# A change to a kernel

A Trainium2 kernel in raw Bass. Each change is traced through the code before it is run; then its result is given, and at the end why.

## The inputs

From the reference program:

~~~python
kernel_name = 'mk_lm_tower_d2_tok_ids1024_r4_1f61da'
~~~

The reference program's inputs, by name, type and shape:

~~~text
x: int32 [8, 256]
L0_tok_head_weight_proj: float32 [256, 256]
L0_tok_head_weight: float32 [256, 5002]
L0_tok_tail_weight_proj_0: float32 [256, 64]
L0_tok_tail_weight_0: float32 [64, 15000]
L0_tok_tail_weight_proj_1: float32 [256, 16]
L0_tok_tail_weight_1: float32 [16, 30000]
L0_attn_Wq: float32 [4, 256, 256]
L0_attn_bq: float32 [4, 256]
L0_attn_Wk: float32 [4, 256, 256]
L0_attn_bk: float32 [4, 256]
L0_attn_Wv: float32 [4, 256, 256]
L0_attn_bv: float32 [4, 256]
L0_attn_Wo: float32 [4, 256, 256]
L0_attn_bo: float32 [4, 256]
L0_attn_ln1_s: float32 [4, 256]
L0_attn_ln1_b: float32 [4, 256]
L0_attn_W1: float32 [4, 256, 1024]
L0_attn_b1: float32 [4, 1024]
L0_attn_W2: float32 [4, 1024, 256]
L0_attn_b2: float32 [4, 256]
L0_attn_ln2_s: float32 [4, 256]
L0_attn_ln2_b: float32 [4, 256]
L0_ffn_Ws1: float32 [256, 128]
L0_ffn_Ws2: float32 [128, 256]
L0_ffn_W1: float32 [8, 256, 128]
L0_ffn_W2: float32 [8, 128, 256]
L0_ffn_Wr: float32 [256, 8]
L1_attn_Wq: float32 [16, 16, 16]
L1_attn_Wp: float32 [256, 256]
L1_attn_bp: float32 [256]
L1_ffn_gate_weight: float32 [64, 256]
L1_ffn_e_bias: float32 [64]
L1_ffn_w1: float32 [64, 128, 256]
L1_ffn_w2: float32 [64, 256, 128]
L1_ffn_w3: float32 [64, 128, 256]
L1_ffn_shared_gate: float32 [256, 256]
L1_ffn_shared_up: float32 [256, 256]
L1_ffn_shared_down: float32 [256, 256]
~~~

## The kernel

This version passes the check below. Parts that the changes do not touch are left out, as marked.

~~~python
import numpy as np
import concourse.bass as bass
from concourse import mybir
from contextlib import ExitStack
F32 = mybir.dt.float32
BF16 = mybir.dt.bfloat16
I32 = mybir.dt.int32
U32 = mybir.dt.uint32
ALU = mybir.AluOpType
ACT = mybir.ActivationFunctionType
AX = mybir.AxisListType
P = 128
T = 2048
D = 256
KD = D // P
NT = T // P
CH = 512
NC = T // CH
TPC = CH // P
SEQ = 256
# ... lines 21 to 23 left out
EW = sum(EMB)
# ... lines 25 to 34 left out
    def __init__(self, eng, sem, base=0):
        self.eng, self.sem, self.base, self.n = eng, sem, base, 0
# ... lines 37 to 40 left out
def make_identity(nc, ident, made, eng):
    eng.memset(ident[:, :], 0.0).then_inc(made, 1)
    eng.wait_ge(made, 1)
    eng.affine_select(out=ident[:, :], in_=ident[:, :], compare_op=ALU.not_equal, fill=1.0,
                      base=0, pattern=[[-1, P]], channel_multiplier=1).then_inc(made, 1)
# ... lines 46 to 49 left out
        last = dve.bn_stats(stats[:, j, :], src[:, j, :])
# ... lines 51 to 53 left out
        last = dve.bn_aggr(mv[:, j, :], stats[:, j, :])
# ... lines 55 to 58 left out
        last = dve.tensor_scalar(dst[:, j, :], src[:, j, :], mv[:, j, 0:1], rstd[:, j:j + 1],
                                 ALU.subtract, ALU.mult)
    return last
def embed_phase(nc, ctx0, g, a):
    ctx = ExitStack()
    with nc.cleanup_on_exit(), ctx:
        def sb(name, shape, dt=F32):
            return ctx.enter_context(nc.sbuf_tensor(name, shape, dt))
        def pb(name, shape, dt=F32):
            return ctx.enter_context(nc.psum_tensor(name, shape, dt))
        def sem(name):
            return nc.alloc_semaphore(name)
        ids = sb("e_ids", [P, NT], I32)
        idx = sb("e_idx", [P, 3, NT], I32)
        rows = sb("e_rows", [P, NT, EW])
        proj = sb("e_proj", [P, 3, D])
        rowsT = sb("e_rowsT", [P, 2, 3, P])
        stats = sb("e_stats", [P, TPC, 6])
# ... lines 77 to 92 left out
        s_y = sem("e_projected")
        s_h = sem("e_h_ready")
# ... lines 95 to 103 left out
        ident, h, XT = g["ident"], g["h"], g["XT"]
# ... lines 105 to 211 left out
        last = dve.bn_aggr(mv[:, t, :], stats[:, t, :])
# ... lines 213 to 221 left out
ITEMS = BLOCKS * NC
RING = 4
PER_STEP = 3 * KD + KF + KD + KD
# ... lines 225 to 235 left out
def blocks_phase(nc, ctx0, g, a):
    ctx = ExitStack()
    with nc.cleanup_on_exit(), ctx:
        def sb(name, shape, dt=F32):
            return ctx.enter_context(nc.sbuf_tensor(name, shape, dt))
        def pb(name, shape, dt=F32):
            return ctx.enter_context(nc.psum_tensor(name, shape, dt))
        def sem(name):
            return nc.alloc_semaphore(name)
        ident, XT = g["ident"], g["XT"]
# ... lines 246 to 273 left out
        stats = sb("b_stats", [P, TPC, 6])
# ... lines 275 to 282 left out
        pR = [pb(f"b_pR{i}", [P, CH]) for i in range(KD)]
# ... lines 284 to 296 left out
        s_h = sem("b_h_ready")
# ... lines 298 to 342 left out
        def _(pe):
            def body(s, l):
# ... lines 345 to 347 left out
                at = NC * PER_STEP * l
# ... lines 349 to 427 left out
        def _(act):
# ... lines 429 to 431 left out
            def body(s, l):
# ... lines 433 to 435 left out
                at = NC * PER_STEP * l
# ... lines 437 to 511 left out
        def _(pool):
# ... lines 513 to 524 left out
            ROWS, SUMS = SLOTS // ITEMS, T // ITEMS
# ... lines 526 to 534 left out
        def _(dve):
# ... lines 536 to 538 left out
            def body(s, l):
# ... lines 540 to 604 left out
def shared0_phase(nc, ctx0, g, a):
    ctx = ExitStack()
    with ctx:
        def sb(name, shape, dt=F32):
            return ctx.enter_context(nc.sbuf_tensor(name, shape, dt))
        def pb(name, shape, dt=F32):
            return ctx.enter_context(nc.psum_tensor(name, shape, dt))
        def sem(name):
            return ctx.enter_context(nc.semaphore(name))
        ident, h, XT, prob = g["ident"], g["h"], g["XT"], g["prob"]
# ... lines 615 to 617 left out
        stats = sb("f_stats", [P, NT, 6])
# ... lines 619 to 633 left out
        pR = [pb(f"f_pR{i}", [P, CH]) for i in range(KD)]
        pL = pb("f_pL", [P, 512])
        pH = pb("f_pH", [P, CH])
        pD = pb("f_pD", [P, TPC, D])
        s_w = sem("f_weights_loaded")
        s_mh = sem("f_mhalf_made")
        s_n = sem("f_rows_natural")
        s_nr = sem("f_rows_added")
# ... lines 642 to 657 left out
        s_c = sem("f_count_done")
# ... lines 659 to 665 left out
        def _(pe):
# ... lines 667 to 701 left out
            pe.matmul(pL[:, 0:1], g["ones"][:, :], most[:, :], start=True, stop=True).then_inc(s_c, 1)
        @block.scalar
        def _(act):
# ... lines 705 to 710 left out
            for c in range(NC):
# ... lines 712 to 714 left out
                act.activation(relu[:, :], pH[:, :], ACT.Relu).then_inc(s_re, 1)
# ... lines 716 to 726 left out
        def _(dve):
            chain = Chain(dve, s_dve)
            for c in range(NC):
                hc = h[:, c * TPC:(c + 1) * TPC, :]
                dve.wait_ge(s_n, c + 1)
                dve.tensor_tensor(hc, hc, (pN, pD)[c % 2][:, :, :], ALU.add).then_inc(s_nr, 1)
                dve.wait_ge(s_nr, c + 1)
# ... lines 734 to 737 left out
            for c in range(NC):
# ... lines 739 to 758 left out
                dve.tensor_tensor(hc, hc, pD[:, :, :], ALU.add).then_inc(s_ha, 1)
            dve.wait_ge(s_lr, NC)
            dve.tensor_reduce(most[:, :], prob[:, :, :], AX.XY, ALU.max).then_inc(s_mo, 1)
            dve.wait_ge(s_c, 1)
# ... lines 763 to 765 left out
def routed0_phase(nc, ctx0, g, a):
    ctx = ExitStack()
    with ctx:
        def sb(name, shape, dt=F32):
            return ctx.enter_context(nc.sbuf_tensor(name, shape, dt))
        def sem(name):
            return ctx.enter_context(nc.semaphore(name))
# ... lines 773 to 778 left out
        pH = ctx.enter_context(nc.psum_tensor("r_pH", [P, CH], F32))
        pD = ctx.enter_context(nc.psum_tensor("r_pD", [P, TPC, D], F32))
        s_w = sem("r_weights_loaded")
# ... lines 782 to 789 left out
        def _(sp):
            any_routed = sp.value_load(flag[0:1, 0:1], min_val=0, max_val=P)
            with sp.If(any_routed > 0):
                with sp.Fori(0, EXPERTS0) as e:
                    sp.wait_ge(s_d, NC * e + 1)
                    sp.dma_start(w1[:, :, :], a["w1r"][bass.ds(e, 1), :, :].rearrange("e (k p) n -> p (e k) n", p=P)).then_inc(s_w, 16)
                    sp.dma_start(w2[:, :], a["w2r"][bass.ds(e, 1), :, :].rearrange("e p n -> p (e n)")).then_inc(s_w, 16)
                sp.nop()
        @block.tensor
        def _(pe):
            any_routed = pe.value_load(flag[0:1, 0:1], min_val=0, max_val=P)
            with pe.If(any_routed > 0):
                pe.sem_inc(s_d, 1)
                with pe.Fori(0, EXPERTS0) as e:
                    pe.wait_ge(s_w, 32 * e + 32)
                    for c in range(NC):
                        for k in range(KD):
                            last = pe.matmul(pH[:, :], w1[:, k, :], XT[:, k, c * CH:(c + 1) * CH], start=(k == 0), stop=(k == KD - 1))
# ... lines 808 to 815 left out
        def _(act):
            any_routed = act.value_load(flag[0:1, 0:1], min_val=0, max_val=P)
            with act.If(any_routed > 0):
                with act.Fori(0, EXPERTS0) as e:
                    for c in range(NC):
                        act.wait_ge(s_h1, NC * e + c + 1)
                        act.activation(relu[:, :], pH[:, :], ACT.Relu).then_inc(s_re, 1)
                act.nop()
        @block.vector
        def _(dve):
            any_routed = dve.value_load(flag[0:1, 0:1], min_val=0, max_val=P)
            with dve.If(any_routed > 0):
                dve.sem_inc(s_ha, 1)
                with dve.Fori(0, EXPERTS0) as e:
                    dve.tensor_copy(pe_col[:, :], prob[:, :, bass.ds(e, 1)]).then_inc(s_pr, 1)
                    dve.wait_ge(s_pr, e + 1)
                    for c in range(NC):
                        dve.wait_ge(s_re, NC * e + c + 1)
                        dve.tensor_tensor(act2[:, :], relu[:, :], relu[:, :], ALU.mult).then_inc(s_sq, 1)
                        dve.wait_ge(s_d, NC * e + c + 2)
                        for j in range(TPC):
                            t = c * TPC + j
                            last = dve.scalar_tensor_tensor(h[:, t, :], pD[:, j, :], pe_col[:, t:t + 1], h[:, t, :],
                                                            ALU.mult, ALU.add)
                        last.then_inc(s_ha, 1)
                        dve.wait_ge(s_ha, NC * e + c + 2)
                dve.nop()
HEADS = 16
# ... lines 844 to 850 stand in the diff
ERING = 2 * QUAD
def queries_phase(nc, ctx0, g, a):
    ctx = ExitStack()
    with ctx:
        def sb(name, shape, dt=F32):
            return ctx.enter_context(nc.sbuf_tensor(name, shape, dt))
        def pb(name, shape, dt=F32):
            return ctx.enter_context(nc.psum_tensor(name, shape, dt))
        def sem(name):
            return ctx.enter_context(nc.semaphore(name))
        ident, h, qn = g["ident"], g["h"], g["qn"]
        wq = sb("q_wq", [P, 2, KD, P])
        stats = sb("q_stats", [P, NT, 6])
# ... lines 864 to 867 left out
        xn = sb("q_xn", [P, 2, TPC, D])
        xT = sb("q_xT", [P, 2, KD, CH])
        part = sb("q_part", [P, 2, SPLIT, KD, CH], BF16)
        rest = sb("q_rest", [P, KD, CH])
        pR = [pb(f"q_pR{i}", [P, CH]) for i in range(KD)]
        pQ = [pb(f"q_pQ{i}", [P, CH]) for i in range(KD)]
        pN = [pb(f"q_pN{i}", [P, 2, D]) for i in range(2)]
        s_w = sem("q_weights_loaded")
        s_c = sem("q_constants_made")
# ... lines 877 to 892 left out
        def _(sp):
            sp.dma_start(wq[:, :, :, :], a["wq1"].rearrange("i k p n -> p i k n")).then_inc(s_w, 16)
            for c in range(NC):
                sp.wait_ge(s_p3, c + 1)
                for i in range(SPLIT):
                    for k in range(KD):
                        sp.dma_start(g["qparts"][c * CH // SEQ:(c + 1) * CH // SEQ, k, i, :, :].rearrange("s p t -> p s t"),
                                     part[:, c % 2, i, k, :].rearrange("p (s t) -> p s t", t=SEQ)).then_inc(s_st[c % 2], 16)
            for i in range(2):
                sp.wait_ge(s_st[i], 16 * SPLIT * KD * NC // 2)
        @block.gpsimd
        def _(pool):
            pool.memset(mhalf[:, :], -0.5).then_inc(s_c, 1)
# ... lines 906 to 918 stand in the diff
            def xn_transposed(c):
                pe.wait_ge(s_xn, c + 1)
                if c:
                    pe.wait_ge(s_x, c)
                to_columns(pe, pR, xn[:, c % 2, :, :], ident).then_inc(s_r, 1)
            xn_transposed(0)
            for c in range(NC):
                pe.wait_ge(s_x, c + 1)
                if c:
                    pe.wait_ge(s_r1, c)
                for k in range(KD):
                    last = pe.matmul(pQ[k][:, :], wq[:, 0, k, :], xT[:, c % 2, k, :], start=True, stop=True)
                last.then_inc(s_q, 1)
# ... lines 932 to 941 left out
        def _(act):
            def x_copied(c):
# ... lines 944 to 946 left out
                for k in range(KD):
                    last = act.activation(xT[:, c % 2, k, :], pR[k][:, :], ACT.Copy)
                last.then_inc(s_x, 1)
            x_copied(0)
            for c in range(NC):
                act.wait_ge(s_q, c + 1)
                if c >= 2:
                    act.wait_ge(s_st[c % 2], 16 * SPLIT * KD * (c // 2))
# ... lines 955 to 958 left out
                act.activation(part[:, c % 2, 1, :, :], rest[:, :, :], ACT.Copy).then_inc(s_p2, 1)
# ... lines 960 to 962 left out
        def _(dve):
            chain = Chain(dve, s_dve)
            dve.tensor_copy(g["ident_b"][:, :], ident[:, :]).then_inc(s_dve, 1)
            chain.n += 1
            for t in range(NT):
                last = dve.bn_stats(stats[:, t, :], h[:, t, :])
            rows_scaled = normaliser(dve, chain, last, h, stats, mv, veps, 1e-5, s_ve, s_rs, rstd)
            rows_scaled(0, xn[:, 0, :, :]).then_inc(s_xn, 1)
            for c in range(NC):
# ... lines 972 to 978 left out
                for k in range(KD):
                    last = dve.tensor_tensor(rest[:, k, :], pQ[k][:, :], part[:, c % 2, 0, k, :], ALU.subtract)
                last.then_inc(s_r1, 1)
                dve.wait_ge(s_n, c + 1)
                for i in range(2):
                    last = dve.tensor_copy(qn[:, c * TPC + 2 * i:c * TPC + 2 * i + 2, :, :],
                                           pN[i][:, :, :].rearrange("p a (h d) -> p a h d", d=DH))
                last.then_inc(s_ne, 1)
                dve.wait_ge(s_p2, c + 1)
                dve.wait_ge(s_r1, c + 1)
                dve.tensor_tensor(part[:, c % 2, 2, :, :], rest[:, :, :], part[:, c % 2, 1, :, :], ALU.subtract).then_inc(s_p3, 1)
            dve.wait_ge(s_ne, NC)
def attention_phase(nc, ctx0, g, a):
    ctx = ExitStack()
    with ctx:
        def sb(name, shape, dt=F32):
            return ctx.enter_context(nc.sbuf_tensor(name, shape, dt))
        def pb(name, shape, dt=F32):
# ... lines 997 to 1015 stand in the diff
        y = sb("a_y", [P, NTS, D])
        yT = sb("a_yT", [P, KD, SEQ])
# ... lines 1018 to 1026 stand in the diff
        s_pk = [sem(f"a_packs{i}_loaded") for i in range(PACKS)]
        s_qs = sem("a_qs_ready")
        s_s = sem("a_scores_done")
        s_m = sem("a_max_ready")
        s_nr = sem("a_max_parts_ready")
        s_sp = sem("a_max_rest_ready")
        s_nt = sem("a_max_transposed")
        s_nte = sem("a_maxT_ready")
        s_b = sem("a_shifted_done")
        s_e = sem("a_exp_ready")
        s_o = sem("a_heads_done")
        s_ot = sem("a_quad_copied")
        s_r = sem("a_quad_transposed")
        s_rr = sem("a_sums_inverted")
        s_y = sem("a_y_ready")
        s_yt = sem("a_y_transposed")
# ... lines 1043 to 1078 stand in the diff
                for j in range(NTS):
                    last = pool.tensor_copy(qs[:, n % PACKS, j, :, 0:DH], qn[:, NTS * n + j, :, :])
# ... lines 1081 to 1119 stand in the diff
                    for part in range(QUAD):
                        hd = k * QUAD + part
# ... lines 1122 to 1222 stand in the diff
                dve.tensor_tensor(nrest[:, :, :], nmax[:, :, :], npart[:, :, 0:HEADS], ALU.subtract).then_inc(s_sp, 1)
                dve.wait_ge(s_sp, n + 1)
                dve.tensor_copy(npart[:, :, HEADS:2 * HEADS], nrest[:, :, :]).then_inc(s_nr, 1)
# ... lines 1226 to 1279 stand in the diff
CAP = 256
NG = 8
TG = 4
EPG = NEXP // NG
ROUTE_SCALE = 2.5
SLOTS = NEXP * CAP
XW = D + 1 + NEXP
SPE = CAP // P
KSTEP = 2
KSTEPS = TOPK // KSTEP
KS = 2
HID = 128
def router_phase(nc, ctx0, g, a):
    ctx = ExitStack()
    with ctx:
        def sb(name, shape, dt=F32):
            return ctx.enter_context(nc.sbuf_tensor(name, shape, dt))
        def pb(name, shape, dt=F32):
            return ctx.enter_context(nc.psum_tensor(name, shape, dt))
        def sem(name):
            return ctx.enter_context(nc.semaphore(name))
        ident, h, ones_b, before, xT = (g[n] for n in ("ident", "h", "ones_b", "before", "XT"))
# ... lines 1302 to 1304 left out
        sdown = sb("m_sdown", [P, KS, D])
# ... lines 1306 to 1337 left out
        slot = sb("m_slot", [P, TPC, NEXP])
# ... lines 1339 to 1349 left out
        pR = [pb(f"m_pR{i}", [P, CH]) for i in range(KD)]
# ... lines 1351 to 1353 left out
        pA = [pb(f"m_pA{i}", [P, CH]) for i in range(2 * KS)]
        s_w = sem("m_weights_loaded")
        s_c = sem("m_constants_made")
# ... lines 1357 to 1366 left out
        s_m = sem("m_mask_ready")
        s_p = sem("m_ranks_done")
# ... lines 1369 to 1378 left out
        s_h = sem("m_h_added")
        block = ctx.enter_context(nc.Block())
        @block.sync
        def _(sp):
            sp.dma_start(gate[:, :, :], a["gate"].rearrange("(k p) n -> p k n", p=P)).then_inc(s_w, 16)
            sp.dma_start(ebias[:, :], a["ebias"].rearrange("(o n) -> o n", o=1).to_broadcast([P, NEXP])).then_inc(s_w, 16)
            sp.dma_start(sgate[:, :, :], a["sgate"].rearrange("(k p) n -> p k n", p=P)).then_inc(s_w, 16)
            sp.dma_start(sup[:, :, :], a["sup"].rearrange("(k p) n -> p k n", p=P)).then_inc(s_w, 16)
            sp.dma_start(sdown[:, :, :], a["sdown"].rearrange("(k p) n -> p k n", p=P)).then_inc(s_w, 16)
            for l in range(NC):
                sp.wait_ge(s_h, l + 1)
# ... lines 1390 to 1393 left out
        def _(pool):
            pool.memset(mhalf[:, :], -0.5).then_inc(s_c, 1)
            pool.memset(ones_b[:, :], 1.0).then_inc(s_c, 1)
            pool.memset(before[:, :], 1.0).then_inc(s_c, 1)
            pool.memset(lower[:, :, :], 1.0).then_inc(s_c, 1)
            pool.wait_ge(s_c, 4)
            pool.affine_select(out=before[:, :], in_=before[:, :], compare_op=ALU.is_gt, fill=0.0, base=0,
                               pattern=[[1, P]], channel_multiplier=-1).then_inc(s_c, 1)
            pool.affine_select(out=lower[:, :, :], in_=lower[:, :, :], compare_op=ALU.is_gt, fill=0.0, base=0,
                               pattern=[[1, NG], [-1, NG]], channel_multiplier=0).then_inc(s_c, 1)
            pool.iota(first_i[:, :], [[CAP, NEXP]], base=1, channel_multiplier=0).then_inc(s_c, 1)
            pool.iota(tok_i[:, :], [[P, NT]], base=0, channel_multiplier=1).then_inc(s_c, 1)
# ... lines 1406 to 1503 left out
        def _(dve):
# ... lines 1505 to 1581 left out
            def shared_added(l):
                dve.wait_ge(s_d, l + 1)
                for i in range(2):
                    rows = h[:, l * TPC + 2 * i:l * TPC + 2 * i + 2, :]
# ... lines 1586 to 1615 left out
RINGX = 4
# ... lines 1617 to 1628 left out
def experts_phase(nc, ctx0, g, a):
    ctx = ExitStack()
    with ctx:
        def sb(name, shape, dt=F32):
            return ctx.enter_context(nc.sbuf_tensor(name, shape, dt))
        def pb(name, shape, dt=F32):
            return ctx.enter_context(nc.psum_tensor(name, shape, dt))
        def sem(name):
            return ctx.enter_context(nc.semaphore(name))
        ident, taken, ones_b, before = g["ident"], g["taken"], g["ones_b"], g["before"]
# ... lines 1639 to 1648 left out
        sel = sb("x_sel", [P, P])
        count = sb("x_count", [1, 1])
# ... lines 1651 to 1653 left out
        both = sb("x_both", [1, 1])
# ... lines 1655 to 1657 left out
        rows = sb("x_rows", [P, RINGX, SPE, XW])
# ... lines 1659 to 1670 left out
        s_c = sem("x_chosen_counted")
# ... lines 1672 to 1680 left out
        s_o = sem("x_sums_joined")
# ... lines 1682 to 1688 left out
        s_y = sem("x_down_done")
# ... lines 1690 to 1695 left out
        def _(sp):
            chosen = load_chosen(sp)
            def load(i, u, used=None):
                e = sp.value_load(erow[0:1, 0, u], min_val=0, max_val=NEXP - 1)
                at = sp.value_load(erow[0:1, 1, u], min_val=0, max_val=NEXP)
# ... lines 1701 to 1727 left out
        def _(pool):
            pool.iota(unit_i[:, :], [[1, P]], base=0, channel_multiplier=0).then_inc(s_i, 1)
            pool.iota(expert_i[:, :], [[0, P]], base=0, channel_multiplier=1).then_inc(s_i, 1)
# ... lines 1731 to 1739 left out
            def body(s, l):
                if 2 <= s:
                    e = s - 2
                    pool.wait_ge(s_ye, RINGX * l + e + 3)
                    pool.wait_ge(s_ad[e % 2], 32 * (RINGX // 2 * l + e // 2) + 64)
                    pool.sem_inc(s_turn, 1)
                    for i in range(SPE):
                        pool.indirect_dma_start(
                            sums[e % 2][:, :], bass.IndirectOffsetOnAxis(ap=home[:, e % RINGX, i:i + 1].bitcast(U32), axis=0),
                            ye[:, e % RINGX, i, :], None, bounds_check=T + CAP - 1, oob_is_err=True,
                            compute_op=ALU.add).then_inc(s_ad[e % 2], 16)
            expert_steps(pool, chosen, body)
            pool.wait_ge(s_end, 1)
            JOIN = 4
            for i in range(JOIN):
                part = slice(i * T // JOIN, (i + 1) * T // JOIN)
                pool.dma_start(g["out"][part, :], g["odd"][part, :], accum_op=ALU.add, max_dma_last_dim=8192).then_inc(s_o, 16)
            pool.wait_ge(s_o, 16 * JOIN)
        @block.tensor
        def _(pe):
            pe.matmul(pX[0][:, 0:P], taken[:, :], ones_b[:, :], start=True, stop=True).then_inc(s_c, 1)
# ... lines 1761 to 1768 left out
            def body(s, l):
                i0 = RINGX * l
                pe.wait_ge(s_rw[s % RINGX], 16 * (l + s // RINGX + 1))
                for i in range(SPE):
                    for k in range(KD):
                        last = pe.transpose(pX[s % 2][:, k * CAP + i * P:k * CAP + (i + 1) * P],
                                            rows[:, s % RINGX, i, k * P:(k + 1) * P], ident[:, :])
                last.then_inc(s_t, 1)
                if 1 <= s:
                    e = s - 1
                    pe.wait_ge(s_wt[e % RINGX], 16 * (l + e // RINGX + 1))
                    pe.wait_ge(s_xt, i0 + e + 1)
                    for u in range(2):
                        for k in range(KD):
                            o = (u * KD + k) * HID
                            last = pe.matmul(pU[e % 2][:, u, :], wt[:, e % RINGX, o:o + HID],
                                             rowsT[:, e % RINGX, k * CAP:(k + 1) * CAP], start=(k == 0), stop=(k == KD - 1))
                    last.then_inc(s_u, 1)
                if 2 <= s:
                    e = s - 2
                    pe.wait_ge(s_hd, i0 + e + 1)
                    pe.wait_ge(s_ye, i0 + e + 1)
                    for i in range(SPE):
                        last = pe.matmul(pY[e % 2][:, i, :], hid[:, e % RINGX, i * P:(i + 1) * P],
                                         wt[:, e % RINGX, 2 * KD * HID:], start=True, stop=True)
                    last.then_inc(s_y, 1)
            expert_steps(pe, chosen, body)
        @block.scalar
        def _(act):
            def body(s, l):
                i0 = RINGX * l
                act.wait_ge(s_t, i0 + s + 1)
                act.activation(rowsT[:, s % RINGX, :], pX[s % 2][:, :], ACT.Copy).then_inc(s_xt, 1)
                if 1 <= s:
                    e = s - 1
                    act.wait_ge(s_u, i0 + e + 1)
                    act.activation(sg[:, e % RINGX, :], pU[e % 2][:, 0, :], ACT.Sigmoid).then_inc(s_sg, 1)
                if 2 <= s:
                    e = s - 2
                    act.wait_ge(s_y, i0 + e + 1)
                    act.wait_ge(s_ad[e % 2], 32 * (RINGX // 2 * l + e // 2) + 32)
                    for i in range(SPE):
                        last = act.activation(ye[:, e % RINGX, i, :], pY[e % 2][:, i, :], ACT.Copy, scale=share[:, e % RINGX, i:i + 1])
                    last.then_inc(s_ye, 1)
# ... lines 1813 to 1817 left out
        def _(dve):
# ... lines 1819 to 1823 left out
            dve.wait_ge(s_c, 1)
# ... lines 1825 to 1827 left out
            dve.tensor_copy(count[:, :], pX[1][0:1, P:P + 1])
            link(dve.tensor_copy(place[:, :], pX[1][:, 0:1]))
            dve.scalar_tensor_tensor(sel[:, :], unit[:, :], place[:, :], chosen[:, :], ALU.is_equal, ALU.mult).then_inc(s_se, 1)
            link(dve.tensor_scalar(below[:, :, :].rearrange("o g h -> o (g h)"), unit[0:1, 0:NEXP:RINGX // 2], count[:, :], None,
                                   ALU.is_lt))
            link(dve.tensor_reduce(groups[:, :], below[:, :, :].rearrange("o g h -> o h g"), AX.X, ALU.add))
            dve.tensor_copy(counts[:, 0:1], count[:, :])
            dve.tensor_scalar(counts[:, 1:3], groups[:, :], 1.0, 16.0, ALU.add, ALU.mult)
            link(dve.tensor_tensor(both[:, :], groups[:, 0:1], groups[:, 1:2], ALU.add))
            dve.tensor_scalar(counts[:, 3:4], groups[:, 0:1], 16.0, None, ALU.mult)
            dve.tensor_scalar(counts[:, 4:5], both[:, :], 32.0, 64.0, ALU.mult, ALU.add)
            dve.wait_ge(s_lt, 1)
            dve.tensor_copy(erow[:, 0, :], pU[0][0:1, 1, 0:P])
            link(dve.tensor_scalar(erow[:, 1, :], pU[0][0:1, 1, P:2 * P], float(NEXP), None, ALU.add))
            dve.sem_inc(s_tb, 1)
            n_chosen = load_chosen(dve)
            def addressed(s, l):
                e = dve.value_load(erow[0:1, 0, bass.ds(RINGX * l + s, 1)], min_val=0, max_val=NEXP - 1)
                dve.wait_ge(s_rw[s % RINGX], 16 * (l + s // RINGX + 1))
                dve.wait_ge(s_ad[s % 2], 32 * (RINGX // 2 * l + s // 2) + 32)
                dve.tensor_copy(home[:, s % RINGX, :], rows[:, s % RINGX, :, D])
                dve.tensor_copy(share[:, s % RINGX, :], rows[:, s % RINGX, :, bass.ds(e + D + 1, 1)].rearrange("p i o -> p (i o)")).then_inc(s_hm, 1)
            def body(s, l):
                addressed(s, l)
                if 1 <= s:
                    e = s - 1
                    n = RINGX * l + e + 1
                    dve.wait_ge(s_sg, n)
                    dve.tensor_tensor(sgg[:, e % RINGX, :], sg[:, e % RINGX, :], pU[e % 2][:, 0, :], ALU.mult).then_inc(s_g1, 1)
                    dve.wait_ge(s_g1, n)
                    dve.tensor_tensor(hid[:, e % RINGX, :], sgg[:, e % RINGX, :], pU[e % 2][:, 1, :], ALU.mult).then_inc(s_hd, 1)
            expert_steps(dve, n_chosen, body)
# ... lines 1860 to 1866 stand in the diff
    g["taken"] = ctx.enter_context(nc.sbuf_tensor("taken", [P, P], BF16))
    g["ones_b"] = ctx.enter_context(nc.sbuf_tensor("ones_b", [P, P], BF16))
    g["before"] = ctx.enter_context(nc.sbuf_tensor("before", [P, P], BF16))
def build(nc, a, out):
    ctx = ExitStack()
    with ctx:
        g = {}
        g["ident"] = ctx.enter_context(nc.sbuf_tensor("ident", [P, P], F32))
        g["ones"] = ctx.enter_context(nc.sbuf_tensor("ones", [P, P], F32))
        g["h"] = ctx.enter_context(nc.sbuf_tensor("h", [P, NT, D], F32))
        g["XT"] = ctx.enter_context(nc.sbuf_tensor("XT", [P, KD, T], F32))
        g["prob"] = ctx.enter_context(nc.sbuf_tensor("prob", [P, NT, EXPERTS0], F32))
        g["routed"] = ctx.enter_context(nc.sbuf_tensor("routed", [P, 1], I32))
        g["qparts"] = nc.dram_tensor("qparts", (SEQS, KD, SPLIT, P, SEQ), BF16, kind="Internal").ap()
        g["xe"] = nc.dram_tensor("xe", (SLOTS + CAP, XW), F32, kind="Internal").ap()
        g["odd"] = nc.dram_tensor("odd", (T + CAP, D), F32, kind="Internal").ap()
        g["out"] = out
        g["carrier"] = ctx.enter_context(nc.sbuf_tensor("carrier", [P, 1], F32))
        g["junk"] = ctx.enter_context(nc.sbuf_tensor("junk", [P, 4, SEQ], F32))
# ... lines 1886 to 1894 left out
def kernel(**inputs):
# ... lines 1896 to 1906 left out
    for hd in range(P // DH):
        rows = slice(hd * DH, (hd + 1) * DH)
# ... lines 1909 to 1936 left out
~~~

## The check

Each version is built for the chip and then run in the instruction-level simulator with its race detector on. The run must end, and the outputs must be finite and agree with the reference within bounds. A version can fail by a data race, a semaphore race, a deadlock, NaN or inf, wrong values, a read of memory that it has not written, or a refusal by the build. The simulator fills memory that was never written with NaN and refuses most reads of bytes that still belong to an earlier tile. The race detector takes semaphore waits and drains, with what follows from them, as order. Queue order serves between TensorE's matmuls and transposes, except in the row-tile case below; on another engine it does not order a compute instruction's write after an earlier compute instruction's read, whatever the distance. It also counts as data races, when nothing orders them, two engines on one PSUM bank and 32-partition quadrant, reads included; two matmuls from different row tiles of one tiling mode into one bank and quadrant; and two Pool instructions in which different Q7 cores both read or both write the same 16 partitions, the cores being counted from each operand's start partition. A wait on an engine's compute instruction covers its earlier compute instructions. Most reads of SBUF or PSUM bytes last written under another tensor's name are refused, padding included.

## Change 1, to the kernel above

~~~diff
--- before.py
+++ after.py
@@ -844,7 +844,8 @@
 DH = 16
 SEQS = T // SEQ
 SPLIT = 3
-PAIRS = ((0, 3), (1, 3), (2, 2))
+PAIRS = ((0, 3), (1, 2), (2, 1))
+ROWS = DH * sum(n for _, n in PAIRS)
 QUAD = 4
 HW = P // QUAD
 PACKS = 3
@@ -906,13 +907,6 @@
             pool.wait_ge(s_c, 1)
             pool.wait_ge(s_ve, 1)
             pool.tensor_tensor(rstd[:, :], veps[:, :], mhalf[:, :], ALU.pow).then_inc(s_rs, 1)
-            sel = g["sel"]
-            pool.memset(sel[:, :, :], 0.0).then_inc(s_c, 1)
-            for i in range(SPLIT):
-                pool.wait_ge(s_c, 2 + i)
-                pool.affine_select(out=sel[:, :, :], in_=sel[:, :, :], compare_op=ALU.not_equal, fill=1.0,
-                                   base=-HEADS * i, pattern=[[-1, HEADS], [0, P]], channel_multiplier=1).then_inc(s_c, 1)
-            pool.wait_ge(s_c, 2 + SPLIT)
         @block.tensor
         def _(pe):
             pe.wait_ge(s_w, 16)
@@ -997,19 +991,19 @@
             return ctx.enter_context(nc.psum_tensor(name, shape, dt))
         def sem(name):
             return ctx.enter_context(nc.semaphore(name))
-        ident, h, qn, sel = g["ident"], g["h"], g["qn"], g["sel"]
+        ident, h, qn = g["ident"], g["h"], g["qn"]
         NTS = SEQ // P
+        AHEAD, ONES = 8, 6
         QUADS = HEADS // QUAD
         wp = sb("a_wp", [P, KD, D])
-        bp = sb("a_bp", [1, D])
-        one = sb("a_one", [1, P])
+        bp = sb("a_bp", [P, D])
         left = sb("a_left", [P, PACKS, HEADS, SEQ], BF16)
         right = sb("a_right", [P, PACKS, HEADS, SEQ], BF16)
         qs = sb("a_qs", [P, PACKS, NTS, HEADS, HW])
         nmax = sb("a_nmax", [P, NTS, HEADS])
         nrest = sb("a_nrest", [P, NTS, HEADS])
         npart = sb("a_npart", [P, NTS, P], BF16)
-        nT = sb("a_nT", [P, PACKS, SEQ], BF16)
+        nT = sb("a_nT", [SPLIT * HEADS, PACKS, SEQ], BF16)
         ET = sb("a_ET", [P, ERING, NTS, SEQ])
         OT = sb("a_OT", [P, 2, SEQ])
         rrec = sb("a_rrec", [P, QUADS, NTS, QUAD])
@@ -1018,9 +1012,10 @@
         pA = [pb(f"a_pA{i}", [P, NTS, SEQ]) for i in range(2)]
         pB = [pb(f"a_pB{i}", [P, NTS, SEQ]) for i in range(2)]
         pO = [pb(f"a_pO{i}", [P, SEQ]) for i in range(2)]
-        pR = pb("a_pR", [P, NTS, P])
+        pRM = pb("a_pRM", [P, 2, NTS, P])
+        pR = pRM[:, 0, :, :]
         pC = pb("a_pC", [P, KD, SEQ])
-        pM = pC[:, 0, :].bitcast(BF16)[:, 0:SEQ]
+        pM = pRM[:, 1, :, :].rearrange("p t q -> p (t q)").bitcast(BF16)[:, 0:SEQ]
         pH = pC[:, :, :].rearrange("p k t -> p (k t)").rearrange("p (n d) -> p n d", d=D)
         s_w = sem("a_weights_loaded")
         s_one = sem("a_constants_made")
@@ -1043,36 +1038,63 @@
         s_yte = sem("a_yT_ready")
         s_p = sem("a_projected")
         s_h = sem("a_h_added")
+        s_bp = sem("a_bias_loaded")
+        s_hb = sem("a_bias_added")
+        s_sf = [sem(f"a_shift{i}_landed") for i in range(PACKS)]
         block = ctx.enter_context(nc.Block())
-        def sequences(eng, body):
-            body(0, 0)
-            with eng.Fori(0, (SEQS - 2) // PACKS) as l:
-                for i in range(1, PACKS + 1):
-                    body(i, l)
-            body(SEQS - 1, 0)
+        def maxima_by(step):
+            if step < 0:
+                return HEADS
+            return min(SEQS * HEADS, HEADS + min(step + 1 + AHEAD, (3 * (step + 1) + 1) // 2))
+        def maxima_at(step):
+            return range(maxima_by(step - 1), maxima_by(step))
+        def turned_at(n):
+            return next(u for u in range(SEQS * HEADS) if maxima_by(u) >= HEADS * (n + 1)) + 2
+        turns = {turned_at(n): n for n in range(1, SEQS)}
         @block.sync
         def _(sp):
             sp.dma_start(wp[:, :, :], a["wp"].rearrange("(k p) n -> p k n", p=P)).then_inc(s_w, 16)
-            sp.dma_start(bp[:, :], a["bp"].rearrange("(o n) -> o n", o=1)).then_inc(s_w, 16)
-            for n in range(SEQS):
+            sp.dma_start(bp[:, :], a["bp"].rearrange("(o n) -> o n", o=1).to_broadcast([P, D])).then_inc(s_bp, 16)
+            def operands(n):
                 if n >= PACKS:
                     sp.wait_ge(s_b, HEADS * (n - PACKS + 1))
+                at = 0
                 for part, count in PAIRS:
-                    at = slice(part * SPLIT * DH, (part * SPLIT + count) * DH)
+                    here = slice(at, at + count * DH)
+                    at += count * DH
                     for k in range(KD):
                         hd = slice(k * (HEADS // KD), (k + 1) * (HEADS // KD))
-                        sp.dma_start(right[at, n % PACKS, hd, :].rearrange("r h t -> r (h t)"),
+                        sp.dma_start(right[here, n % PACKS, hd, :].rearrange("r h t -> r (h t)"),
                                      g["qparts"][n, k, 0:count].rearrange("s (r h) t -> r s (h t)", r=DH))\
                             .then_inc(s_pk[n % PACKS], 16)
-                        sp.dma_start(left[at, n % PACKS, hd, :].rearrange("r h t -> r (h t)"),
+                        sp.dma_start(left[here, n % PACKS, hd, :].rearrange("r h t -> r (h t)"),
                                      g["qparts"][n, k, part].rearrange("(r h) t -> r (h t)", r=DH).unsqueeze(1)
                                      .to_broadcast([DH, count, HEADS // KD * SEQ])).then_inc(s_pk[n % PACKS], 16)
+            def shift(n):
+                sp.wait_ge(s_nte, n + 1)
+                if n >= PACKS:
+                    sp.wait_ge(s_b, HEADS * (n - PACKS + 1))
+                sp.dma_start(right[ROWS:ROWS + SPLIT, n % PACKS, :, :], nT[:, n % PACKS, :]).then_inc(s_sf[n % PACKS], 16)
+            for n in range(PACKS):
+                operands(n)
+            sp.wait_ge(s_one, ONES)
+            for n in range(SEQS):
+                shift(n)
+                if 1 <= n and n + PACKS - 1 < SEQS:
+                    operands(n + PACKS - 1)
         @block.gpsimd
         def _(pool):
-            pool.memset(one[:, :], 1.0).then_inc(s_one, 1)
+            pool.memset(left[ROWS:, :, :, :], 0.0).then_inc(s_one, 1)
+            pool.memset(right[ROWS:, :, :, :], 0.0).then_inc(s_one, 1)
+            pool.wait_ge(s_one, 2)
+            pool.memset(left[ROWS:ROWS + SPLIT, :, :, :], 1.0).then_inc(s_one, 1)
             pool.memset(npart[:, :, :], 0.0).then_inc(s_one, 1)
             pool.memset(qs[:, :, :, :, DH:DH + 1], 1.0).then_inc(s_one, 1)
             pool.memset(qs[:, :, :, :, DH + 1:], 0.0).then_inc(s_one, 1)
+            pool.wait_ge(s_bp, 16)
+            for n in range(SEQS):
+                rows = h[:, NTS * n:NTS * (n + 1), :]
+                pool.tensor_tensor(rows, rows, bp[:, :].unsqueeze(1).to_broadcast([P, NTS, D]), ALU.add).then_inc(s_hb, 1)
             for n in range(SEQS):
                 if n >= PACKS:
                     pool.wait_ge(s_o, QUADS * (n - PACKS + 1))
@@ -1081,39 +1103,39 @@
                 last.then_inc(s_qs, 1)
         @block.tensor
         def _(pe):
-            pe.wait_ge(s_one, 4)
-            pe.wait_ge(s_w, 32)
-            def maxima(i, l, hd):
-                slot, n = i % PACKS, HEADS * (PACKS * l + i) + hd
+            pe.wait_ge(s_one, ONES)
+            pe.wait_ge(s_w, 16)
+            def maxima(m):
+                n, hd = divmod(m, HEADS)
+                slot = n % PACKS
                 if hd == 0:
-                    pe.wait_ge(s_pk[slot], 16 * 2 * KD * len(PAIRS) * (l + i // PACKS + 1))
-                if i or hd >= 2:
-                    pe.wait_ge(s_m, n - 1)
+                    pe.wait_ge(s_pk[slot], 16 * 2 * KD * len(PAIRS) * (n // PACKS + 1))
+                if m >= 2:
+                    pe.wait_ge(s_m, m - 1)
                 for nt in range(NTS):
-                    last = pe.matmul(pA[hd % 2][:, nt, :], left[:, slot, hd, nt * P:(nt + 1) * P], right[:, slot, hd, :],
+                    last = pe.matmul(pA[hd % 2][:, nt, :], left[0:ROWS, slot, hd, nt * P:(nt + 1) * P], right[0:ROWS, slot, hd, :],
                                      start=True, stop=True)
                 last.then_inc(s_s, 1)
-            def maxima_transposed(i, l):
-                pe.wait_ge(s_nr, 3 * (PACKS * l + i) + 3)
-                if i >= 2:
-                    pe.wait_ge(s_h, PACKS * l + i - 1)
+            def maxima_transposed(n):
+                pe.wait_ge(s_nr, 3 * n + 3)
+                if n:
+                    pe.wait_ge(s_nte, n)
                 for nt in range(NTS):
                     last = pe.transpose(pM[:, nt * P:(nt + 1) * P], npart[:, nt, :], g["ident_b"][:, :])
                 last.then_inc(s_nt, 1)
-            def shifted(i, l, hd):
-                slot, n = i % PACKS, HEADS * (PACKS * l + i) + hd
+            def shifted(n, hd):
+                slot = n % PACKS
                 if hd == 0:
-                    pe.wait_ge(s_nte, PACKS * l + i + 1)
-                pe.wait_ge(s_e, n + 1)
+                    pe.wait_ge(s_sf[slot], 16 * (n // PACKS + 1))
+                pe.wait_ge(s_e, HEADS * n + hd + 1)
                 for mt in range(NTS):
-                    pe.matmul(pB[hd % 2][:, mt, :], left[:, slot, hd, mt * P:(mt + 1) * P], right[:, slot, hd, :],
-                              start=True, stop=False)
-                    last = pe.matmul(pB[hd % 2][:, mt, :], sel[:, hd, :], nT[:, slot, :], start=False, stop=True)
+                    last = pe.matmul(pB[hd % 2][:, mt, :], left[:, slot, hd, mt * P:(mt + 1) * P], right[:, slot, hd, :],
+                                     start=True, stop=True)
                 last.then_inc(s_b, 1)
-            def values(i, l, k):
-                n, slot = QUADS * (PACKS * l + i) + k, i % PACKS
+            def values(i, k):
+                n, slot = QUADS * i + k, i % PACKS
                 if k == 0:
-                    pe.wait_ge(s_qs, PACKS * l + i + 1)
+                    pe.wait_ge(s_qs, i + 1)
                 pe.wait_ge(s_ot, n + 1)
                 pe.wait_ge(s_e, QUAD * (n + 1) + 2)
                 for mt in range(NTS):
@@ -1122,101 +1144,100 @@
                         last = pe.matmul(pO[k % 2][part * HW:(part + 1) * HW, :], qs[:, slot, mt, hd, :],
                                          ET[:, hd % ERING, mt, :], start=(mt == 0), stop=(mt == NTS - 1))
                 last.then_inc(s_o, 1)
-            def quad_transposed(i, l, k):
-                n = QUADS * (PACKS * l + i) + k
+            def quad_transposed(i, k):
+                n = QUADS * i + k
                 pe.wait_ge(s_ot, n + 3)
                 pe.wait_ge(s_y, n + 1)
                 for nt in range(NTS):
                     last = pe.transpose(pR[:, nt, :], OT[:, k % 2, nt * P:(nt + 1) * P], ident[:, :])
                 last.then_inc(s_r, 1)
-            def y_transposed(i, l):
-                pe.wait_ge(s_y, QUADS * (PACKS * l + i + 1) + 1)
-                pe.wait_ge(s_nte, min(i + 2, SEQS) if isinstance(l, int) else PACKS * l + i + 2)
+            def y_transposed(i):
+                pe.wait_ge(s_y, QUADS * (i + 1) + 1)
+                if i:
+                    pe.wait_ge(s_h, i)
                 for nt in range(NTS):
                     for k in range(KD):
                         last = pe.transpose(pC[:, k, nt * P:(nt + 1) * P], y[:, nt, k * P:(k + 1) * P], ident[:, :])
                 last.then_inc(s_yt, 1)
-            def project(i, l):
-                pe.wait_ge(s_yte, PACKS * l + i + 1)
+            def project(i):
+                pe.wait_ge(s_yte, i + 1)
                 for nt in range(NTS):
                     for k in range(KD):
-                        pe.matmul(pH[:, nt, :], yT[:, k, nt * P:(nt + 1) * P], wp[:, k, :], start=(k == 0), stop=False)
-                    last = pe.matmul(pH[:, nt, :], one[:, :], bp[:, :], start=False, stop=True)
+                        last = pe.matmul(pH[:, nt, :], yT[:, k, nt * P:(nt + 1) * P], wp[:, k, :], start=(k == 0), stop=(k == KD - 1))
                 last.then_inc(s_p, 1)
-            def body(i, l):
+            for m in range(HEADS):
+                maxima(m)
+            maxima_transposed(0)
+            for i in range(SEQS):
                 for hd in range(HEADS):
-                    if i < SEQS - 1 and hd < HEADS - 1:
-                        if hd == 0:
-                            maxima(i + 1, l, 0)
-                        maxima(i + 1, l, hd + 1)
-                    shifted(i, l, hd)
+                    u = HEADS * i + hd
+                    if u in turns:
+                        maxima_transposed(turns[u])
+                    for m in maxima_at(u):
+                        maxima(m)
+                    shifted(i, hd)
                     if hd in (7, 11, 15):
-                        values(i, l, hd // QUAD - 1)
+                        values(i, hd // QUAD - 1)
                     if i and hd == 3:
-                        values(i - 1, l, QUADS - 1)
+                        values(i - 1, QUADS - 1)
                     if hd in (9, 13):
-                        quad_transposed(i, l, hd // QUAD - 2)
+                        quad_transposed(i, hd // QUAD - 2)
                     if i and hd in (1, 5):
-                        quad_transposed(i - 1, l, hd // QUAD + 2)
+                        quad_transposed(i - 1, hd // QUAD + 2)
                     if i and hd == 8:
-                        y_transposed(i - 1, l)
+                        y_transposed(i - 1)
                     if i and hd == 10:
-                        project(i - 1, l)
-                if i < SEQS - 1:
-                    maxima_transposed(i + 1, l)
-            for hd in range(HEADS):
-                maxima(0, 0, hd)
-            maxima_transposed(0, 0)
-            sequences(pe, body)
-            values(SEQS - 1, 0, QUADS - 1)
-            quad_transposed(SEQS - 1, 0, QUADS - 2)
-            quad_transposed(SEQS - 1, 0, QUADS - 1)
-            y_transposed(SEQS - 1, 0)
-            project(SEQS - 1, 0)
+                        project(i - 1)
+            values(SEQS - 1, QUADS - 1)
+            quad_transposed(SEQS - 1, QUADS - 2)
+            quad_transposed(SEQS - 1, QUADS - 1)
+            y_transposed(SEQS - 1)
+            project(SEQS - 1)
         @block.scalar
         def _(act):
             for i in range(2):
                 act.sem_inc(s_e, 1)
                 act.sem_inc(s_ot, 1)
-            def maxima_copied(i, l):
-                act.wait_ge(s_nt, PACKS * l + i + 1)
-                act.activation(nT[:, i % PACKS, :], pM, ACT.Copy).then_inc(s_nte, 1)
-            def quad_copied(i, l, k):
-                n = QUADS * (PACKS * l + i) + k
+            def maxima_copied(n):
+                act.wait_ge(s_nt, n + 1)
+                act.activation(nT[:, n % PACKS, :], pM[0:SPLIT * HEADS, :], ACT.Copy).then_inc(s_nte, 1)
+            def quad_copied(i, k):
+                n = QUADS * i + k
                 act.wait_ge(s_o, n + 1)
                 act.wait_ge(s_r, n + 1)
                 act.activation(OT[:, k % 2, :], pO[k % 2][:, :], ACT.Copy).then_inc(s_ot, 1)
-            def y_copied(i, l):
-                act.wait_ge(s_yt, PACKS * l + i + 1)
+            def y_copied(i):
+                act.wait_ge(s_yt, i + 1)
                 act.activation(yT[:, :, :], pC[:, :, :], ACT.Copy).then_inc(s_yte, 1)
-            def body(i, l):
+            maxima_copied(0)
+            for i in range(SEQS):
                 for hd in range(HEADS):
-                    n = HEADS * (PACKS * l + i) + hd
+                    n = HEADS * i + hd
+                    if n - 1 in turns:
+                        maxima_copied(turns[n - 1])
                     act.wait_ge(s_b, n + 1)
                     if hd % QUAD == 0 and (i or hd >= ERING):
-                        act.wait_ge(s_o, QUADS * (PACKS * l + i) + hd // QUAD - 1)
+                        act.wait_ge(s_o, QUADS * i + hd // QUAD - 1)
                     act.activation(ET[:, hd % ERING, :, :], pB[hd % 2][:, :, :], ACT.Exp, scale=4.0).then_inc(s_e, 1)
                     if hd in (7, 11, 15):
-                        quad_copied(i, l, hd // QUAD - 1)
+                        quad_copied(i, hd // QUAD - 1)
                     if i and hd == 3:
-                        quad_copied(i - 1, l, QUADS - 1)
+                        quad_copied(i - 1, QUADS - 1)
                     if i and hd == 9:
-                        y_copied(i - 1, l)
-                if i < SEQS - 1:
-                    maxima_copied(i + 1, l)
-            maxima_copied(0, 0)
-            sequences(act, body)
-            quad_copied(SEQS - 1, 0, QUADS - 1)
-            y_copied(SEQS - 1, 0)
+                        y_copied(i - 1)
+            quad_copied(SEQS - 1, QUADS - 1)
+            y_copied(SEQS - 1)
         @block.vector
         def _(dve):
-            def maximum(i, l, hd):
-                dve.wait_ge(s_s, HEADS * (PACKS * l + i) + hd + 1)
+            def maximum(m):
+                hd = m % HEADS
+                dve.wait_ge(s_s, m + 1)
                 dve.tensor_reduce(nmax[:, :, hd], pA[hd % 2][:, :, :], AX.X, ALU.max, negate=True).then_inc(s_m, 1)
-            def split(i, l):
-                n = PACKS * l + i
+                if hd == HEADS - 1:
+                    split(m // HEADS)
+            def split(n):
                 dve.wait_ge(s_m, HEADS * (n + 1))
-                if i:
+                if n:
                     dve.wait_ge(s_nt, n)
                 dve.tensor_copy(npart[:, :, 0:HEADS], nmax[:, :, :]).then_inc(s_nr, 1)
                 dve.wait_ge(s_nr, 3 * n + 1)
@@ -1226,54 +1247,44 @@
                 dve.wait_ge(s_nr, 3 * n + 2)
                 dve.tensor_tensor(npart[:, :, 2 * HEADS:SPLIT * HEADS], nrest[:, :, :], npart[:, :, HEADS:2 * HEADS], ALU.subtract)\
                     .then_inc(s_nr, 1)
-            def divide(i, l, k):
-                n = QUADS * (PACKS * l + i) + k
-                quad = pR[:, :, :].rearrange("p t (g c) -> p t g c", c=HW)
+            def divide(i, k):
+                n = QUADS * i + k
+                quad = pR.rearrange("p t (g c) -> p t g c", c=HW)
                 dve.wait_ge(s_r, n + 3)
                 dve.reciprocal(rrec[:, k, :, :], quad[:, :, :, DH]).then_inc(s_rr, 1)
                 dve.wait_ge(s_rr, n + 1)
                 if k == 0 and i:
-                    dve.wait_ge(s_yt, PACKS * l + i)
+                    dve.wait_ge(s_yt, i)
                 dve.tensor_tensor(y[:, :, k * QUAD * DH:(k + 1) * QUAD * DH].rearrange("p t (g d) -> p t g d", d=DH),
                                   quad[:, :, :, 0:DH], rrec[:, k, :, :].unsqueeze(3).to_broadcast([P, NTS, QUAD, DH]), ALU.mult)\
                     .then_inc(s_y, 1)
-            def add(i, l):
-                n = PACKS * l + i
-                dve.wait_ge(s_p, n + 1)
-                rows = h[:, NTS * i:NTS * (i + 1), :] if isinstance(l, int) else h[:, bass.ds(NTS * n, NTS), :]
+            def add(i):
+                dve.wait_ge(s_p, i + 1)
+                dve.wait_ge(s_hb, i + 1)
+                rows = h[:, NTS * i:NTS * (i + 1), :]
                 dve.tensor_tensor(rows, rows, pH[:, :, :], ALU.add).then_inc(s_h, 1)
-                dve.wait_ge(s_h, n + 1)
-                for j in range(NTS):
-                    t = NTS * n + j
-                    if isinstance(l, int):
-                        dve.bn_stats(g["stats"][:, t, :], h[:, t, :])
-                    else:
-                        dve.bn_stats(g["stats"][:, bass.ds(t, 1), :], h[:, bass.ds(t, 1), :])
-            def body(i, l):
-                for hd in range(HEADS):
-                    if i < SEQS - 1 and hd < HEADS - 1:
-                        if hd == 0:
-                            maximum(i + 1, l, 0)
-                        maximum(i + 1, l, hd + 1)
-                        if hd == HEADS - 2:
-                            split(i + 1, l)
-                    if hd in (10, 14):
-                        divide(i, l, hd // QUAD - 2)
-                    if i and hd in (2, 6):
-                        divide(i - 1, l, hd // QUAD + 2)
-                    if i and hd == 11:
-                        add(i - 1, l)
-            dve.wait_ge(s_one, 4)
+                dve.wait_ge(s_h, i + 1)
+                for t in range(NTS * i, NTS * (i + 1)):
+                    dve.bn_stats(g["stats"][:, t, :], h[:, t, :])
+            dve.wait_ge(s_one, ONES)
             dve.sem_inc(s_y, 1)
             for i in range(2):
                 dve.sem_inc(s_r, 1)
-            for hd in range(HEADS):
-                maximum(0, 0, hd)
-            split(0, 0)
-            sequences(dve, body)
-            divide(SEQS - 1, 0, QUADS - 2)
-            divide(SEQS - 1, 0, QUADS - 1)
-            add(SEQS - 1, 0)
+            for m in range(HEADS):
+                maximum(m)
+            for i in range(SEQS):
+                for hd in range(HEADS):
+                    for m in maxima_at(HEADS * i + hd):
+                        maximum(m)
+                    if hd in (10, 14):
+                        divide(i, hd // QUAD - 2)
+                    if i and hd in (2, 6):
+                        divide(i - 1, hd // QUAD + 2)
+                    if i and hd == 11:
+                        add(i - 1)
+            divide(SEQS - 1, QUADS - 2)
+            divide(SEQS - 1, QUADS - 1)
+            add(SEQS - 1)
             dve.wait_ge(s_h, SEQS)
 NEXP = 64
 TOPK = 8
@@ -1860,7 +1871,6 @@
 def second_layer_tensors(nc, ctx, g):
     g["ident_b"] = ctx.enter_context(nc.sbuf_tensor("ident_b", [P, P], BF16))
     g["qn"] = ctx.enter_context(nc.sbuf_tensor("qn", [P, NT, HEADS, DH], F32))
-    g["sel"] = ctx.enter_context(nc.sbuf_tensor("sel", [P, HEADS, P], BF16))
     g["stats"] = ctx.enter_context(nc.sbuf_tensor("stats", [P, NT, 6], F32))
     g["ksteps"] = ctx.enter_context(nc.sbuf_tensor("ksteps", [1, NT], I32))
     g["kwait"] = ctx.enter_context(nc.sbuf_tensor("kwait", [1, 1], I32))
~~~

### Trace

1. The hunks.
- `PAIRS` becomes counts 3, 2, 1; `ROWS` = 16·6 = 96.
- Queries phase: the `sel` block and its `s_c` waits leave Pool.
- Attention buffers: `bp` is [128, 256], `one` goes, `nT` has 48 partitions; `AHEAD, ONES = 8, 6`.
- PSUM: `pRM` [128, 2, 2, 128] fp32 now holds both `pR` and `pM`; `pM` leaves `pC`.
- New semaphores `s_bp`, `s_hb`, `s_sf`; `maxima_by`, `turns` replace `sequences`.
- SP: packed operand rows, new `shift` DMA from `nT` into `right[96:99]`.
- Pool: memsets of rows 96 up, bias added into `h`.
- PE, ACT, DVE: unrolled loops, changed waits, bias matmul removed.
- `g["sel"]` removed.

2. Queries phase. The removed waits `s_c` ≥ 2..5 counted only the removed increments. `pool.wait_ge(s_c, 1)` is now met by the one `mhalf` memset. Lines 877 to 892 and others of that phase are left out.

3. Schedule numbers. SEQS = 8, NTS = 2, QUADS = 4. `maxima_by(u)` = 16 + min(u+9, (3u+4)//2), capped at 128. For u = 0, 1, 2, 3 it gives 18, 19, 21, 22; u = 9 gives 31, u = 10 gives 33, u = 13 gives 37, u = 14 gives 39, and from there u+25.
`turned_at(1)`: first u reaching 32 is 10, so 12. `turned_at(2)`: u = 23, so 25. Then 41, 57, 73, 89, 105. As (i, hd): 12 = (0, 12), 25 = (1, 9), 41 = (2, 9), up to 105 = (6, 9).

4. Operand rows. `here` runs 0:48, 48:80, 80:96; `maxima` reads `0:ROWS`. Each `operands(n)` issues 3·2·2 = 12 DMAs, 192 on `s_pk`, equal to `16 * 2 * KD * len(PAIRS)`. Rows 96 to 127 come from Pool: two zero memsets, `pool.wait_ge(s_one, 2)`, then ones in `left[96:99]`. Six increments match `ONES`, and SP, PE and DVE wait for 6. After `wait_ge(s_one, 2)` come four memsets without waits; three start at partition 0 on different tensors, so each Q7 core keeps its own partitions. `operands(0..2)` write rows 0 to 95 only, disjoint from the memsets.

5. The shift. `nT[0:48, slot, :]` holds row part·16+hd; the destination `right[96:99, slot, :, :]` is 3 × 16 × 256 elements, the same 12288 in the same flat order. Whether the builder accepts these unlike shapes, 3 partitions against 48 and both in SBUF, on the two sides of a DMA is not printed, and the Trainium skill does not say. With ones in `left[96:99]`, `shifted` adds the three parts of −max of query t to column t. `shift(n)` waits `s_nte` ≥ n+1 and, for n ≥ 3, `s_b` ≥ 16(n−2), which covers the last reader of the slot. `nT` slot reuse: `maxima_copied(3)` follows turn 41 on PE, later than `shifted(0,0)`, which waited `s_sf[0]` ≥ 16, so the DMA read is finished.

6. Can SP and PE lock? SP order: shift(0), shift(1), operands(3), shift(2), operands(4). `operands(3)` waits `s_b` ≥ 16; PE needs it at `maxima(48)`, issued at u = 24. `shift(1)` needs `maxima_copied(1)`, ACT step 13, and PE needs it at u = 16. `shift(2)` needs ACT step 26, PE at u = 32. `operands(4)` waits `s_b` ≥ 32, needed at m = 64, u = 40. `maxima_transposed(1)` at u = 12 needs `s_nr` ≥ 6 from `split(1)`, which DVE reaches at step 10 after m = 31. Every need points backward in step number.

7. Bias. Pool adds `bp` after `s_bp` ≥ 16, one increment per sequence; `add(i)` waits `s_hb` ≥ i+1 before touching the same rows. `s_w` now has one DMA and PE waits 16. `project` writes `pH` with start on k = 0 for each nt, groups in sequence.

8. Bank `pC`. `y_transposed(i)` waits `s_h` ≥ i, so `add(i−1)` has read `pH`; that add followed `project(i−1)`, which followed `s_yte` ≥ i. `project(i)` waits `s_yte` ≥ i+1. The bank passes PE, ACT, PE, DVE in turn.

9. Bank `pRM`. Size is 2·2·128·4 = 2048 bytes a partition, one bank; the total is 2+2+2+1+1 = 8 banks. `pR` is bytes 0 to 1023, `pM` is bytes 1024 to 1535. The Trainium skill, "PSUM — Partial Sum Buffer", states that two engines in one bank and quadrant collide even at different addresses, reads included. The users are: PE writes `pM` (`maxima_transposed`, 128 partitions), ACT reads `pM[0:48]` (`maxima_copied`, quadrants 0 and 1), PE writes `pR` (`quad_transposed`), DVE reads `pR` (`divide`, 128 partitions).

10. Sequence 0: is ACT's first copy ordered? `maxima_copied(0)` leads through `s_nte`, `shift(0)`, `s_sf[0]` to `shifted(0,0)`, ahead of any `pR` write. That pair is safe.

11. Turn 12: is `divide(0,0)` finished before PE writes `pM`? PE runs `quad_transposed(0,0)` at u = 9. DVE step 10 runs `maximum(31)`, `split(1)`, `maximum(32)`, then `divide(0,0)`, whose reciprocal and multiply read `pR`. PE at u = 12 runs `maxima_transposed(1)` with waits `s_nr` ≥ 6 and `s_nte` ≥ 1. `s_nr` ≥ 6 comes from `split(1)`, ahead of the divide. PE's waits on `s_m` so far: steps 10 and 11 issue m = 31, 32, 33 (`maxima_by(11)` = 16 + 18 = 34), the last waiting `s_m` ≥ 32, which is `maximum(31)`, also ahead of the divide. PE's last `s_y` wait was ≥ 1, the opening `sem_inc`. Through ACT: its waits so far are `s_b`, `s_o`, and `s_r` ≥ 2 at most in `quad_copied(0,1)`, met by DVE's opening increments. No chain carries the divide to PE before u = 12. In the other direction, the divide waits `s_r` ≥ 3 and `s_rr` only, never `s_nt`. A PE write and a DVE read share the bank and all four quadrants with no order.

12. The next pair. `maxima_copied(1)` at ACT step 13 reads `pM`. PE at u = 13 runs `quad_transposed(0,1)`, waiting `s_ot` ≥ 4 (`quad_copied(0,1)`, ACT step 11) and `s_y` ≥ 2. `shifted(0,13)` waited `s_e` ≥ 14, the Exp of hd 11. Neither covers ACT step 13, and ACT's copy waits only `s_nt` ≥ 2. An ACT read meets a PE write in quadrants 0 and 1. At turn 25, `maxima_copied(2)` and `quad_transposed(1,0)` repeat the pattern.

13. Values. Dropping pairs (1,2) and (2,1) removes terms near 2^-24 relative size, about that of one fp32 rounding. Space: `sel` frees 4 KiB.

14. Weighing. Counts, slots and deadlock checks close in steps 4 to 8. The bank conflict of step 11 lacks an ordering chain on every schedule and is met first, in sequence 0; step 12 follows one step later. A builder refusal of the `shift` DMA shape is possible but rests on nothing printed. The forecast is a data race on the `pRM` bank.

Verdict before the run: it fails with a data race (chance of passing: 4 in 100).

### Result

The version failed with a data race.

~~~text
RaceCondition: Serialization hazard (Pool instruction with Q7 core 0 writing SBUF partitions 96-111 then Pool instruction with Q7 core 6 writing SBUF partitions 96-111): the earlier instruction is Pool instruction #137 and engine Pool is only synchronized with Pool instructions through #136 when the current instruction issues; two Q7 cores both reading, or both writing, the same 16 SBUF partitions at the same time can corrupt data and hang the Pool engine (seen on trn2 hardware). Make the Pool engine wait for the earlier instruction's completion before it issues the current one.
Earlier instruction:
I-4510 :  PL Memset wait:S[a_constants_made]>=2 out=[dt.bfloat16@a_left_set+1179648:[[12288, 3], [1, 12288]]] mode=Const constant=16256  update:S[a_constants_made]++1
Current instruction:
I-4511 :  PL Memset out=[dt.bfloat16@a_npart_set:[[256, 128], [1, 256]]] mode=Const constant=0  update:S[a_constants_made]++1
~~~

## Trying a fix

Step 4 denied this fault. `pool.memset(left[ROWS:ROWS + SPLIT, :, :, :], 1.0)` starts at partition 96, so its core 0 writes there: the message's instruction #137, I-4510. `pool.memset(npart[:, :, :], 0.0)`, I-4511, starts at 0, so its core 6 writes 96-111. The only wait, `s_one` ≥ 2, stands before #137, hence synchronization through #136. The changed memset at `ROWS` set this off. A repair can supply a wait for `s_one` ≥ 3 between the two; the following Pool operands printed in this phase all start at 0. The hidden `pRM` race of steps 11 and 12 is the same lack of order: `maxima_transposed` must wait for the last divide, and `quad_transposed` for the last `maxima_copied`. Waits on PE serve both, since PE writes before each reader.

~~~diff
--- before.py
+++ after.py
@@ -1089,4 +1089,5 @@
             pool.wait_ge(s_one, 2)
             pool.memset(left[ROWS:ROWS + SPLIT, :, :, :], 1.0).then_inc(s_one, 1)
+            pool.wait_ge(s_one, 3)
             pool.memset(npart[:, :, :], 0.0).then_inc(s_one, 1)
             pool.memset(qs[:, :, :, :, DH:DH + 1], 1.0).then_inc(s_one, 1)
@@ -1121,4 +1122,5 @@
                 if n:
                     pe.wait_ge(s_nte, n)
+                    pe.wait_ge(s_y, max(1, QUADS * (n - 1)) + 1)
                 for nt in range(NTS):
                     last = pe.transpose(pM[:, nt * P:(nt + 1) * P], npart[:, nt, :], g["ident_b"][:, :])
@@ -1148,4 +1150,5 @@
                 n = QUADS * i + k
                 pe.wait_ge(s_ot, n + 3)
+                pe.wait_ge(s_nte, min(i + 2, SEQS) if i or k else 1)
                 pe.wait_ge(s_y, n + 1)
                 for nt in range(NTS):
~~~

The third increment of `s_one` closes the Pool pair. At turn 12 one quad precedes, so `s_y` ≥ 2; at (i, 9), 4i quads precede, so `s_y` ≥ 4i+1. `quad_transposed` counts i+2 copies, capped at 8, but 1 for the first quad. The tightest wait, quad (1, 0) for `s_nte` ≥ 3, needs ACT step 26, which needs only `shifted(1, 9)`, already issued. A deadlock seems unlikely; left-out lines or another hidden race remain the risk. Chance of passing: 85 in 100.

The patched version passed the check.

The run confirms the Pool wait, which cures the reported fault. It was not run on a chip. Both bank waits are in the passing version, but no run tested either alone, so the need for them rests on reading the code. The wait keeps the `npart` memset from overlapping the ones memset, and the bank waits hold PE for DVE and ACT. "needs only `shifted(1, 9)`" is false: `maxima_transposed(2)` and `y_transposed(0)` are needed too, both issued earlier.

## Why change 1 failed

The check supplies the rule: cores are counted from each operand's start partition, so two Pool writes to different tensors can still meet on 16 partitions, and queue order does not part them. Before the change the `npart` memset was safe because its printed Pool neighbours also started at partition 0. The message reports corruption and hangs seen on trn2.

The trace in hindsight. The outcome was reached by a wrong cause: steps 11 and 12 decided the forecast on the `pRM` bank, a fault that no run reached before the waits for it were in place. Step 4 held the real fault and closed it. "so each Q7 core keeps its own partitions" is false, since the remaining memset starts at partition 96. Its "on different tensors" is wrong as well, since two of the three memsets write `qs`, in different columns.

Step 14's "is met first" is false: the Pool pair stopped the run earlier. Step 11's "its waits so far are `s_b`, `s_o`, and `s_r`" omits `s_nt` ≥ 1, without changing the finding. Step 2 rested on left-out lines. The doubt over the `shift` DMA shape is settled: the patched version built and passed with that DMA unchanged.

To carry over. When a change adds or moves a Pool instruction, or takes away a wait beside one, compare the start partitions of its operands with those of the Pool instructions that no wait parts from it, whatever tensors they touch. If different cores, counted from the start partition, both write or both read the same 16 partitions, look for a wait between them.
